# A change to a kernel

A Trainium2 kernel in Tile. Each change is traced through the code before it is run; then its result is given, and at the end why.

## The inputs

From the reference program:

~~~python
kernel_name = 'mk_adj_preln_d4_adj_128_24b017'
~~~

The reference program's inputs, by name, type and shape:

~~~text
x: float32 [2708, 128]
adj: float32 [2708, 2708]
L0_gnn_W1: float32 [128, 128]
L0_gnn_b1: float32 [128]
L0_gnn_W2: float32 [128, 128]
L0_gnn_b2: float32 [128]
L1_gnn_W: float32 [128, 128]
L1_gnn_a: float32 [1, 256]
L2_gnn_W_self: float32 [128, 128]
L2_gnn_W_neigh: float32 [128, 128]
L3_gnn_kernel: float32 [128, 128]
L3_gnn_bias: float32 [128]
~~~

## The kernel

This version passes the check below. Parts that the changes do not touch are left out, as marked.

~~~python
from contextlib import ExitStack
import concourse.bass as bass
import concourse.tile as tile
from concourse.ap import dram_disjoint_views
from concourse import mybir
from concourse.masks import make_identity
from concourse._compat import with_exitstack
F32 = mybir.dt.float32
U32 = mybir.dt.uint32
BF16 = mybir.dt.bfloat16
AF = mybir.ActivationFunctionType
ALU = mybir.AluOpType
AX = mybir.AxisListType
PSUM = bass.MemoryType.PSUM
DRAM = bass.MemoryType.DRAM
P = 128
TOPK = 4
PER = P - 3
BIG = float(2**23)
@with_exitstack
def kernel_body(
    ctx: ExitStack,
# ... lines 23 to 36 left out
):
    nc = tc.nc
    N, D = x.shape
    assert D == P
    T = -(-N // P)
    TAIL = N - (T - 1) * P
    KBS = [(k0, min(512, N - k0)) for k0 in range(0, N, 512)]
    NKB = len(KBS)
    GROUPS = [(t, min(t + 4, T)) for t in range(0, T, 4)]
    L0_RES = 5
    TAIL_RES = 6
    def width(t):
        return TAIL if t == T - 1 else P
    def cols(t):
        return slice(t * P, t * P + width(t))
    consts = ctx.enter_context(tc.tile_pool(name="consts", bufs=1))
    keep = ctx.enter_context(tc.tile_pool(name="keep", bufs=1))
    small = ctx.enter_context(tc.tile_pool(name="small", bufs=2))
    lay = ctx.enter_context(tc.tile_pool(name="lay", bufs=1))
    big_open = ExitStack()
    big = big_open.enter_context(tc.tile_pool(name="big", bufs=4))
    dram = ctx.enter_context(tc.tile_pool(name="dram", bufs=1, space=DRAM))
    ps_s = ctx.enter_context(tc.tile_pool(name="ps_s", bufs=2, space=PSUM))
    ps_a = ctx.enter_context(tc.tile_pool(name="ps_a", bufs=1, space=PSUM))
    def pin(ins):
        return tc.keep_in_program_order(ins)
    class Ordered:
        def __init__(self, engine):
            self.engine = engine
        def __getattr__(self, name):
            return lambda *a, **k: pin(getattr(self.engine, name)(*a, **k))
# ... lines 68 to 70 left out
    def chunk(i):
        if i in resident:
            return resident[i]
        if i >= T - pools["n"]:
            c = resident[i] = pools["res"].tile([P, N + 1], F32, name=f"res{i}")
        else:
            c = big.tile([P, N + 1], F32, name="chunk", tag="big")
        pin(nc.sync.dma_start(c[: width(i), :N], adjT[i * P : i * P + width(i), :]))
        if i == T - 1:
            pools["apart"] = True
        return c
    def last_rows():
        pools["apart"] = False
        for g in range(1, 4):
            pin(
                nc.sync.dma_start(
                    resident[T - 1][32 * g : 32 * g + TAIL, :N], adjT[(T - 1) * P :, :]
                )
            )
    def spread(y, queue):
        for g in range(1, 4):
            queue.dma_start(y[32 * g : 32 * g + TAIL, T - 1, :], y[:TAIL, T - 1, :])
    COLS = [(0, 2), (2, 4), (4, 8), (8, 12), (12, 16), (16, 20), (20, T)]
    HELD = 29
    AGAIN = 12
    LAST_ROWS = 16
    BANKWISE = 18
    rows_open = ExitStack()
    l0 = ExitStack()
    kept = l0.enter_context(tc.tile_pool(name="l0_kept", bufs=1))
    first_pass = ExitStack()
    blocks = first_pass.enter_context(tc.tile_pool(name="blocks", bufs=1, side="right"))
    held = blocks.tile([P, HELD, 512], F32, name="held")
    tail = blocks.tile([P, N], F32, name="tail")
    xs = keep.tile([P, T, D], F32, name="xs")
    nc.vector.memset(xs[:, T - 1, :], 0.0)
    def load_x(t0, t1):
        pin(
            nc.sync.dma_start(
                xs[:, t0:t1, :], x[t0 * P : t1 * P, :].rearrange("(t p) f -> p t f", p=P)
            )
        )
# ... lines 113 to 115 left out
    def take(i, b):
        if i < BANKWISE and free_late and not (b == 1 and len(free) > T - 1 - BANKWISE):
            return free_late.pop(0)
        return free.pop(0)
    def give(i, b):
        box, k = places.pop((i, b))
        (free if box is held else free_late).append((box, k))
# ... lines 123 to 126 left out
        runs = []
# ... lines 128 to 135 left out
        for box, k, tiles in runs:
# ... lines 137 to 144 left out
    def load_uppers(c):
        t0, t1 = COLS[c]
        e = t1 * P
        for i in range(t0, min(t1, T - 1)):
            r = slice(i * P, (i + 1) * P)
            if i < LAST_ROWS:
                u = uppers[i] = big.tile([P, N + 1], F32, name="upper", tag="big")
                pin(nc.sync.dma_start(u[:, e:N], adjT[r, e:]))
                if i >= AGAIN:
                    pin(nc.sync.dma_start(u[:, :512], adjT[r, :512]))
                continue
            if i == LAST_ROWS:
                uppers["last"] = big.tile([P, N + 1], F32, name="upper", tag="big")
            o = KBS[-1][1] * (i - LAST_ROWS)
            pin(nc.sync.dma_start(uppers["last"][:, o : o + KBS[-1][1]], adjT[r, KBS[-1][0] :]))
            places[i, 0] = box, k = take(i, 0)
            pin(nc.sync.dma_start(box[:, k, :], adjT[r, :512]))
    def load_tail(g):
        pin(nc.sync.dma_start(tail[32 * g : 32 * g + TAIL, :], adjT[(T - 1) * P :, :]))
    for t0, t1 in ((0, 4), (4, 12), (12, T - 1)):
        load_x(t0, t1)
    pin(nc.sync.dma_start(xs[:TAIL, T - 1, :], x[(T - 1) * P :, :]))
    load_columns(0)
    load_tail(0)
    load_uppers(0)
    load_columns(1)
    ident = consts.tile([P, P], F32, name="ident")
    make_identity(nc, ident)
    ones = consts.tile([P, P], F32, name="ones")
    nc.vector.memset(ones, 1.0)
    ln_eps = consts.tile([P, 1], F32, name="ln_eps")
    nc.vector.memset(ln_eps, 1e-5)
    d2_eps = consts.tile([P, 1], F32, name="d2_eps")
    nc.vector.memset(d2_eps, 1e-10)
    def load_w(name, w):
        t = consts.tile([P, P], F32, name=name)
        nc.gpsimd.dma_start(t, w)
        return t
    def load_b(name, b):
        t = consts.tile([P, P], F32, name=name)
        nc.gpsimd.dma_start(t, bass.AP(tensor=b.tensor, offset=b.offset, ap=[[0, P], [1, P]]))
        return t
    w1, w2 = load_w("w1", l0_w1), load_w("w2", l0_w2)
# ... lines 188 to 191 left out
    a_nat = consts.tile([P, 2], F32, name="a_nat")
    with nc.allow_non_contiguous_dma(reason="256 elements"):
        nc.gpsimd.dma_start(
            a_nat, bass.AP(tensor=l1_a.tensor, offset=l1_a.offset, ap=[[1, P], [P, 2]])
        )
    ident_b = consts.tile([P, P], BF16, name="ident_b")
    nc.vector.tensor_copy(ident_b, ident)
    ones_b = consts.tile([P, P], BF16, name="ones_b")
    nc.vector.memset(ones_b, 1.0)
    node_id = consts.tile([P, T], F32, name="node_id")
    nc.gpsimd.iota(node_id, [[P, T]], base=0, channel_multiplier=1, allow_small_or_imprecise_dtypes=True)
    behind = consts.tile([P, T], F32, name="behind")
    nc.gpsimd.iota(behind[:, : T - 1], [[-P, T - 1]], base=N - P + 1, channel_multiplier=0, allow_small_or_imprecise_dtypes=True)
    nc.vector.memset(behind[:, T - 1 :], 1.0)
    forty = consts.tile([P, 1], F32, name="forty")
    nc.vector.memset(forty, 40.0)
    tri = consts.tile([P, P], BF16, name="tri")
    nc.gpsimd.affine_select(
        out=tri, in_=ones_b, pattern=[[-1, P]], compare_op=ALU.is_ge, fill=0.0, base=0, channel_multiplier=1
    )
    pick = ident[:, 0:2]
    minus_b = consts.tile([P, 32], BF16, name="minus_b")
    nc.vector.memset(minus_b, -1.0)
    order_d = dram.tile([P * T, 2], F32, name="order_d")
    nowhere = consts.tile([P, T, 2], F32, name="nowhere")
    nc.vector.memset(nowhere[:, :, 0:1], 1e6)
    nc.vector.memset(nowhere[:, :, 1:2], -1e5)
    nc.vector.memset(nowhere[0:1, 0, 0:1], 0.0)
    nc.vector.memset(nowhere[0:1, 0, 1:2], 88.0)
    source = consts.tile([P, 2], F32, name="source")
    nc.vector.tensor_scalar(
        source[:, 0:1], ident[:, 2:3], -1.0, 1.0, op0=ALU.mult, op1=ALU.add
    )
    nc.vector.tensor_scalar(source[:, 1:2], source[:, 0:1], -1.0, None, op0=ALU.mult)
    nc.gpsimd.dma_start(order_d.rearrange("(p t) c -> p t c", t=T), nowhere)
    LAST = -(-(N - (T - 1) * PER + 4) // 16) * 16
    HALF = KBS[NKB // 2][0]
    table = dram.tile([P * (T - 1) + LAST, N], F32, name="table")
    knot_at = dram.tile([T * PER, 1], F32, name="knot_at")
    turn = [0]
    def evacuate(dst, src):
        turn[0] ^= 1
        if turn[0]:
            nc.vector.tensor_copy(dst, src)
        else:
            nc.scalar.copy(dst, src)
    def acc(b):
        return ps_a.tile([P, 512], F32, name=f"acc{b}")
    def warm(p, n):
        for _ in range(n):
            pin(
                nc.tensor.matmul(
                    p, ident_b, ident_b[:, None, :].to_broadcast([P, 4, P]), start=True, stop=True
                )
            )
    def span(g):
        return slice(GROUPS[g][0] * P, min(GROUPS[g][1] * P, N))
    def layernorm_relu(dst, g):
        t0, t1 = GROUPS[g]
        n = t1 - t0
        st = small.tile([P, 4, 6], F32, name="ln_st")
        mv = small.tile([P, 4, 2], F32, name="ln_mv")
        rs = small.tile([P, 4], F32, name="ln_rs")
        for t in range(t0, t1):
            nc.vector.bn_stats(st[:, t - t0, :], xs[:, t, :])
            nc.vector.bn_aggr(mv[:, t - t0, :], st[:, t - t0, :])
        root = nc.scalar.activation(rs[:, :n], mv[:, :n, 1], AF.Sqrt, bias=ln_eps)
        nc.vector.reciprocal(rs[:, :n], rs[:, :n])
        nm = small.tile([P, 4], F32, name="ln_nm")
# ... lines 261 to 263 left out
        for t in range(t0, t1):
            o = t - t0
            nc.scalar.activation(
# ... lines 267 to 269 left out
                scale=rs[:, o : o + 1],
                bias=nm[:, o : o + 1],
            )
        return root
    def scale_nodes(dst, src, v, t0, t1):
        nc.vector.tensor_tensor(
            dst[:, t0:t1, :],
            src[:, t0:t1, :],
            v[:, t0:t1, None].to_broadcast([P, t1 - t0, D]),
            ALU.mult,
        )
    def inv_sqrt(name, v):
        r = small.tile([P, T], F32, name=name + "_s")
        nc.scalar.activation(r, v, AF.Sqrt)
        d = keep.tile([P, T], F32, name=name)
        nc.vector.reciprocal(d, r)
        return d
    def transposed(dst, src, g, copy=evacuate):
        t0, t1 = GROUPS[g]
        p = ps_s.tile([P, 512], F32, name="ps")
        for t in range(t0, t1):
            o = (t - t0) * P
            nc.tensor.transpose(
                p[:, o : o + width(t)], src[: width(t), t, :], ident[: width(t), : width(t)]
            )
        copy(dst[:, span(g)], p[:, : span(g).stop - span(g).start])
    def node_product(srcT, w, g, use, behind=False):
        t0, t1 = GROUPS[g]
        p = ps_s.tile([P, 4, P], F32, name="ps")
# ... lines 299 to 309 left out
    def aggregate(y, done, more=None, kept=0, back=1, first=1):
        out = [acc(b) for b in range(NKB)]
        last = T - pools["n"]
        def product(i, b):
            k0, n = KBS[b]
            r = slice(32 * (b % 4), 32 * (b % 4) + TAIL) if i == T - 1 else slice(0, P)
            nc.tensor.matmul(
                out[b][:, :n],
                y[r, i, :],
                chunk(i)[r, k0 : k0 + n],
                start=(i == 0),
                stop=(i == T - 2),
            )
# ... lines 323 to 347 left out
    NG = len(GROUPS)
    degs = keep.tile([P, T], F32, name="degs")
    nc.vector.memset(degs, 1.0)
    h0 = lay.tile([P, T, D], F32, name="h0", tag="Z")
    h0T = lay.tile([P, N], F32, name="h0T", tag="T")
    y1 = lay.tile([P, T, D], F32, name="y1", tag="Y")
    hw2 = lay.tile([P, T, D], F32, name="hw2", tag="H")
# ... lines 355 to 357 left out
    def normed0(g):
        t0, t1 = GROUPS[g]
        n = t1 - t0
        st = small.tile([P, 4, 6], F32, name="ln_st")
        mv = small.tile([P, 4, 2], F32, name="ln_mv")
        rs = small.tile([P, 4], F32, name="ln_rs")
        nm = small.tile([P, 4], F32, name="ln_nm")
# ... lines 365 to 386 left out
    def turned0(g):
        t0, t1 = GROUPS[g]
        p = acc(g % 2)
        for t in range(t0, t1):
            o = (t - t0) * P
            pe.transpose(
                p[:, o : o + width(t)], h0[: width(t), t, :], ident[: width(t), : width(t)]
            )
        return p
    def weighted0(g):
        t0, t1 = GROUPS[g]
        for x_, (dst, w) in enumerate(((y1, w1), (hw2, w2))):
# ... lines 399 to 408 left out
    quarters = consts.tile([P, 1], F32, name="quarters")
# ... lines 410 to 412 left out
    totals = lay.tile([P, N], F32, name="totals", tag="U")
    dinv = keep.tile([P, T], F32, name="dinv")
    root = small.tile([P, T], F32, name="dinv_s")
    sums = {}
    SUMMED = 3
    def ones_sum(c, i):
        if c not in sums:
            sums[c] = ps_s.tile([P, 512], F32, name="ps")
# ... lines 421 to 433 left out
    def finish(c):
        t0, t1 = COLS[c]
        p = ps_s.tile([P, 512], F32, name="ps")
# ... lines 437 to 458 left out
    def add(dst, src):
        dve.tensor_tensor(dst, dst, src, ALU.add)
# ... lines 461 to 473 left out
    def add_columns(c):
        t0, t1 = COLS[c]
        b, o = t0 // 4, P * (t0 % 4)
        e = min(t1 * P, N)
        for i in range(t0, T - 1):
            box, k = places[i, b]
            add(totals[:, t0 * P : e], box[:, k, o : o + e - t0 * P])
    begun = set()
    s1 = []
    def product(i, b, last=False):
        if not s1:
            s1.extend(acc(x_) for x_ in range(NKB))
        k0, n = KBS[b]
# ... lines 487 to 504 left out
        for x_, (lhs, rhs, o) in enumerate(parts_):
# ... lines 506 to 531 left out
    for n_, tag in enumerate("ZT"):
        more = lay.tile([P, 5, 512], F32, name=f"more{n_}", tag=tag)
        free_late.extend((more, k) for k in range(5))
    AHEAD = {0: 2, 1: 2, 2: 3, 3: 4, 4: 4}
# ... lines 536 to 548 left out
        for x_, (i, b) in enumerate(steps):
# ... lines 550 to 570 left out
    for x_, (i, b) in enumerate(steps):
# ... lines 572 to 574 left out
    uT = lay.tile([P, N], F32, name="u1T", tag="U")
    z = lay.tile([P, T, D], F32, name="z", tag="Z")
    zT = lay.tile([P, N], F32, name="zT", tag="T")
    sq = keep.tile([P, T, 1], F32, name="sq")
    parts = [kept.tile([P, 4, 4, 32], BF16, name=f"parts{i}") for i in range(2)]
    for v in parts:
        nc.vector.memset(v, 0.0)
    rest = kept.tile([P, T, 2], F32, name="rest")
    sq_rows = kept.tile([P, N], BF16, name="sq_rows")
    nc.vector.memset(z[:, T - 1, :], 0.0)
    def make_z(t, p):
        w = width(t)
        nc.vector.scalar_tensor_tensor(
            z[:w, t, :], p, dinv[:w, t : t + 1], b1[:w, :], op0=ALU.mult, op1=ALU.add
        )
    def z_natural(g):
        t0, t1 = GROUPS[g]
        p = ps_s.tile([P, 4, P], F32, name="ps")
        for t in range(t0, t1):
            pe.transpose(p[: width(t), t - t0, :], uT[:, cols(t)], ident)
        for t in range(t0, t1):
            make_z(t, p[: width(t), t - t0, :])
        zv = z[:, t0:t1, :]
        nc.vector.scalar_tensor_tensor(zv, zv, 0.1, zv, op0=ALU.mult, op1=ALU.max)
        for t in range(t0, t1):
            junk = small.tile([P, D], F32, name="junk")
            nc.scalar.activation(junk, z[:, t, :], AF.Square, accum_out=sq[:, t, :])
    def z_turned(g):
        t0, t1 = GROUPS[g]
        p = ps_s.tile([P, 512], F32, name="ps")
# ... lines 605 to 614 left out
        def four(v):
            return v.to_broadcast([P, n, 4])
# ... lines 617 to 638 left out
    BANKS = (NKB - 1, *range(NKB - 1))
    for x_ in range(NKB + 3):
# ... lines 641 to 650 left out
    res_rows = rows_open.enter_context(tc.tile_pool(name="rows", bufs=1, side="right"))
    res = l0.enter_context(tc.tile_pool(name="l0_res", bufs=1))
# ... lines 653 to 656 left out
    top_v = res.tile([P, T, 8], F32, name="top_v")
    top_i = res.tile([P, T, 8], U32, name="top_i")
    LATE = T - 5
    strips = []
    nc.vector.memset(top_v[:, T - 1, :], 0.0)
    def strip(t):
        if t in (LATE, T - 2, T - 1):
            i = T - L0_RES + (LATE, T - 2, T - 1).index(t)
            return res_rows.tile([P, N + 1], F32, name=f"strip{t}", tag=f"res{i}")[:, :N]
        if t > LATE:
            return lay.tile([P, N], F32, name=f"strip{t}", tag="UZ"[t - LATE - 1])
        return big.tile([P, N + 1], F32, name="strip", tag="big")[:, :N]
# ... lines 669 to 698 left out
    near_u = res.tile([P, T, TOPK], U32, name="near_u")
    near_t = small.tile([P, T, TOPK], U32, name="near_t")
    def row_numbers(w, t0, t1):
        i, q, u = (v[:w, t0:t1, :TOPK] for v in (top_i, near_t, near_u))
        nc.vector.tensor_scalar(q, i, 7, None, op0=ALU.logical_shift_right)
        nc.vector.tensor_scalar(u, i, 127, None, op0=ALU.bitwise_and)
        nc.vector.scalar_tensor_tensor(u, u, float(T), q, op0=ALU.mult, op1=ALU.add)
    def find_last(t):
        w = width(t)
        pin(nc.vector.max_index(top_i[:w, t, :], top_v[:w, t, :], strips[t][:w, :]))
    sim = res.tile([P, T, TOPK], F32, name="sim")
# ... lines 710 to 714 left out
    pin(nc.vector.tensor_scalar(sim, sim, 0.0, None, op0=ALU.max))
    nc.scalar.activation(sim, sim, AF.Ln, bias=d2_eps)
    nc.scalar.activation(sim, sim, AF.Exp, scale=0.5)
    nc.scalar.activation(sim, sim, AF.Exp, scale=-0.5)
    row_numbers(P, 0, LATE)
    deg2 = small.tile([P, T, 1], F32, name="deg2")
    pin(nc.vector.tensor_reduce(deg2, sim, AX.X, ALU.add))
    deg2s = small.tile([P, T], F32, name="deg2s")
    pin(nc.vector.tensor_tensor(deg2s, deg2[:, :, 0], degs, ALU.add))
    dinv2 = keep.tile([P, T], F32, name="dinv2")
    nc.scalar.activation(deg2s, deg2s, AF.Ln)
    nc.scalar.activation(dinv2, deg2s, AF.Exp, scale=-0.5)
    warm(acc(5), 16)
    y2 = lay.tile([P, T, D], F32, name="y2", tag="Y")
    ydr = dram.tile([P * T, D], F32, name="ydr")
# ... lines 730 to 748 left out
    wgT = consts.tile([P, P], F32, name="wgT")
    wga = consts.tile([P, 2], F32, name="wga")
    rep = consts.tile([P, P], F32, name="rep")
    wrow = consts.tile([P, P], F32, name="wrow")
    p = ps_s.tile([P, 512], F32, name="ps")
    pin(nc.tensor.transpose(p[:, :P], wg, ident))
    nc.vector.tensor_copy(wgT, p[:, :P])
    p = ps_s.tile([P, 512], F32, name="ps")
# ... lines 757 to 765 left out
    simd = res.tile([P, T, TOPK], F32, name="simd")
# ... lines 767 to 769 left out
    near_p = res.tile([P, 1], U32, name="near_p")
    simd_p = res.tile([P, 1], F32, name="simd_p")
# ... lines 772 to 776 left out
    four_w = res.tile([P, 32], F32, name="four_w")
# ... lines 778 to 780 left out
    def gathered(idx):
        g = res.tile([P, D], F32, name="gath", bufs=23)
        nc.gpsimd.indirect_dma_start(
            out=g[: idx.shape[0], :],
            out_offset=None,
            in_=ydr[:, :],
            in_offset=bass.IndirectOffsetOnAxis(ap=idx, axis=0),
        )
        return g
    def last_near():
        g = gathered(near_p)
        dve.tensor_scalar(four_w, four_w, simd_p, None, op0=ALU.mult)
        p = ps_s.tile([P, 512], F32, name="ps")
        pe.matmul(p[:TAIL, :P], four_w[:, :TAIL], g, start=True, stop=True)
        return p
    def add_near(t, engine=nc.vector):
        for k in range(TOPK):
            g = gathered(near_u[:, t, k : k + 1])
            engine.scalar_tensor_tensor(
                xs[:, t, :],
                g,
                simd[:, t, k : k + 1],
                xs[:, t, :],
                op0=ALU.mult,
                op1=ALU.add,
            )
            engine = nc.vector if engine is nc.vector else dve
    def vec(name, n=T, dt=F32):
        return keep.tile([P, n], dt, name=name)
    u2T = lay.tile([P, N], F32, name="u2T", tag="U")
    h1 = lay.tile([P, T, D], F32, name="h1", tag="H")
    hT = lay.tile([P, N], F32, name="h1T", tag="T")
    row_all = lay.tile([P, N], F32, name="row_all", tag="Z")
# ... lines 814 to 816 left out
    def add_l0(t, p):
        w = width(t)
        nc.vector.scalar_tensor_tensor(
            xs[:w, t, :], p, dinv2[:w, t : t + 1], xs[:w, t, :], op0=ALU.mult, op1=ALU.add
        )
    def to_x1(g, s2):
        k0, n = KBS[g]
        nc.scalar.copy(u2T[:, k0 : k0 + n], s2[g][:, :n])
        node_product(u2T, None, g, add_l0)
    own = keep.tile([P, T, P], BF16, name="own", tag="own")
    r_ps = []
    def terms(g):
        t0, t1 = GROUPS[g]
        k0, n = KBS[g]
# ... lines 831 to 833 left out
        p = ps_s.tile([P, 512], F32, name="ps")
# ... lines 835 to 841 left out
    def row_sums(g):
        t0, t1 = GROUPS[g]
        prod = res.tile([P, 4, D], F32, name="prod")
        dve.tensor_tensor(
            prod[:, : t1 - t0, :],
            h1[:, t0:t1, :],
            wrow[:, None, :].to_broadcast([P, t1 - t0, D]),
            ALU.mult,
        )
        return prod
    def natural(g, prod):
        t0, t1 = GROUPS[g]
        e = min(t1, T - 1)
        dve.tensor_reduce(r_nat[:, t0:e], prod[:, : e - t0, :], AX.X, ALU.add)
        if e < t1:
            dve.tensor_reduce(
                r_nat[:TAIL, e:t1], prod[:TAIL, e - t0 : t1 - t0, :], AX.X, ALU.add
            )
    def as_row(g):
        t0, t1 = GROUPS[g]
        k0, n = KBS[g]
        p = ps_s.tile([P, 512], F32, name="ps")
        for t in range(t0, t1):
            w = width(t)
            o = (t - t0) * P
            pe.transpose(
                p[:, o : o + w], r_nat[:w, t : t + 1].to_broadcast([w, P]), ident[:w, :w]
            )
        return act.copy(row_all[:, k0 : k0 + n], p[:, :n])
    c_ps = []
    def column_terms(g):
        if not c_ps:
            c_ps.append(acc(1))
        for t in range(*GROUPS[g]):
            pin(
                nc.tensor.matmul(
                    c_ps[0][: width(t), t : t + 1], hT[:, cols(t)], wga[:, 0:1], start=True, stop=True
                )
            )
    def own_tiles(g):
        t0, t1 = GROUPS[g]
        for c0, c1, w in ((t0, min(t1, T - 1), P), (max(t0, T - 1), t1, TAIL)):
            n = c1 - c0
            if n <= 0:
                continue
            rows_ = row_all[:w, c0 * P : c0 * P + n * w].rearrange("p (t f) -> p t f", f=w)
            mine = r_nat[:w, c0:c1, None].to_broadcast([w, n, w])
            o = own[:w, c0:c1, :w]
            pin(nc.vector.tensor_tensor(o, rows_, mine, ALU.is_equal))
            nc.vector.tensor_tensor(o, o, tri[:w, None, :w].to_broadcast([w, n, w]), ALU.mult)
    late = {0: (15,), 1: (16,), 2: (17,), 3: (18,)}
    complete = []
    def done_l0(g, s2):
        if g >= NG - 2:
            complete.append(s2[g])
            return
        to_x1(g, s2)
        layernorm_relu(h1, g)
        for t in late[g]:
            add_near(t, dve)
        if g:
            terms(g - 1)
        if g == 2:
            own_tiles(0)
# ... lines 906 to 911 left out
        k0, n = KBS[g]
        act.copy(u2T[:, k0 : k0 + n], s2[:, :n])
    for g in (E4, E5):
        p = ps_s.tile([P, 4, P], F32, name="ps")
# ... lines 916 to 918 left out
    def x1(g):
        for t in range(*GROUPS[g]):
            w = width(t)
            dve.scalar_tensor_tensor(
                xs[:w, t, :],
                turned[g - E4][:w, t - GROUPS[g][0], :],
                dinv2[:w, t : t + 1],
                xs[:w, t, :],
                op0=ALU.mult,
                op1=ALU.add,
            )
    stats = {
        g: tuple(
            small.tile([P, 4, *n], F32, name="ln_" + name)
# ... lines 933 to 936 left out
    def moments(t):
        st, mv, _, _ = stats[t // 4]
        dve.bn_stats(st[:, t % 4, :], xs[:, t, :])
        dve.bn_aggr(mv[:, t % 4, :], st[:, t % 4, :])
    def roots(g):
        _, mv, rs, _ = stats[g]
        n = GROUPS[g][1] - GROUPS[g][0]
        act.activation(rs[:, :n], mv[:, :n, 1], AF.Sqrt, bias=ln_eps)
# ... lines 945 to 988 left out
    l1 = ExitStack()
    flags = l1.enter_context(tc.tile_pool(name="l1_flags", bufs=3))
    spare = l1.enter_context(tc.tile_pool(name="l1_spare", bufs=1))
    row_turn = [0]
    def rowtile(name):
        i = row_turn[0]
        row_turn[0] = (i + 1) % L0_RES
        return res_rows.tile([P, N + 1], F32, name=name, tag=f"res{T - L0_RES + i}")
    cnt = (acc(2), acc(3))
    PAD = KBS[-1][1] % 32
    r = 32 * ((NKB - 1) % 4)
    nc.vector.memset(cnt[-1][r : r + 32, KBS[-1][1] : KBS[-1][1] + 32 - PAD], 0.0)
    def node_max(name, v, p):
        hi = small.tile([P, 1], F32, name="hi_n")
        nc.vector.tensor_reduce(hi, v, AX.X, ALU.max)
        nc.tensor.matmul(p, hi.to_broadcast([P, P]), ident, start=True, stop=True)
        top = vec(name, 1)
        nc.vector.tensor_reduce(top, p, AX.X, ALU.max)
        return top
    rmax = node_max("rmax", r_nat, r_ps[0][:, 256:384])
# ... lines 1009 to 1011 left out
    nc.vector.tensor_scalar(r_n, r_nat, rmax, None, op0=ALU.subtract)
    w_n = vec("w_n")
    with tc.issue_after(exps.ins):
        nc.scalar.activation(w_n, r_n, AF.Exp, scale=0.01)
    pay = keep.tile([P, T, 2], F32, name="pay")
# ... lines 1017 to 1021 left out
    seen = lay.tile([P, N], BF16, name="seen", tag="H")
    apart = dram_disjoint_views(order_d[:, :], T)
    tot = [ps_s.tile([P, 512], F32, name="ps") for _ in range(2)]
    QUARTER = N // 4
    SPLIT = QUARTER // 2
    assert N % 4 == 0
    def place(t):
# ... lines 1029 to 1031 left out
        def count(c0, c1, what, mask, start, stop):
            b = c0 // 512
            g = 32 * (b % 4)
            nc.tensor.matmul(
                cnt[b // 4][g : g + 32, c0 - 512 * b : c1 - 512 * b],
                what[:w, :32],
                mask,
                start=start,
                stop=stop,
            )
        mk = flags.tile([P, N], BF16, name="mask")
# ... lines 1043 to 1059 left out
        for b, (k0, n) in enumerate(KBS):
# ... lines 1061 to 1064 left out
    def places_of(b):
# ... lines 1066 to 1068 left out
        mine = spare.tile([P, 4, 32], F32, name="mine", bufs=2)
# ... lines 1070 to 1092 left out
    def total_chunk(t, n):
        if t in resident:
            return resident.pop(t)
        if n < 2 or n > 10:
            tag = "YU"[n % 2]
            c = lay.tile([P, N], F32, name="chunk" + tag, tag=tag)
        elif n < 6:
            c = big.tile([P, N + 1], F32, name="chunk", tag="big")
        else:
            c = rowtile("chunk")
        w = width(t)
        pin(nc.sync.dma_start(c[:w, :N], adjT[t * P : t * P + w, :]))
        return c
    def total(x_):
        t = todo[x_]
        w = width(t)
        c = early.pop(t, None) or total_chunk(t, x_ - len(here))
        for half in range(2):
            for g in range(4):
                k0 = QUARTER * g + SPLIT * half
                n = (SPLIT, QUARTER - SPLIT)[half]
                nc.tensor.matmul(
                    tot[half][32 * g : 32 * g + 32, :n],
                    w_n[:w, t : t + 1].to_broadcast([w, 32]),
                    c[:w, k0 : k0 + n],
                    start=(x_ == 0),
                    stop=(x_ == T - 1),
                )
    early = {todo[len(here) + n]: total_chunk(todo[len(here) + n], n) for n in range(2)}
    def node_terms():
        for g in range(E4 - 1, NG):
            column_terms(g)
        nc.vector.tensor_copy(c_nat[:, : T - 1], c_ps[0][:, : T - 1])
        nc.vector.tensor_copy(c_nat[:TAIL, T - 1 :], c_ps[0][:TAIL, T - 1 : T])
        cmax = node_max("cmax", c_nat, c_ps[0][:, 384:512])
        nc.vector.tensor_scalar(cmx, cmax, rmax, -1.0, op0=ALU.add, op1=ALU.mult)
        c_n = vec("c_n")
        nc.vector.tensor_scalar(c_n, c_nat, rmax, None, op0=ALU.add)
        nc.vector.tensor_scalar(hb, c_n, 0.0, -0.495, op0=ALU.max, op1=ALU.mult)
        nc.scalar.activation(s_n, c_n, AF.Exp, scale=0.99)
        nc.scalar.activation(sig, hb, AF.Exp)
    cmx = vec("cmx", 1)
    s_n, sig, hb = vec("s_n"), vec("sig"), vec("hb")
    done = 0
    for t in range(T):
# ... lines 1138 to 1144 left out
        if 1 <= t <= len(here) + 4 or t in (16, 19):
            total(done)
            done += 1
    for x_ in range(done, T):
        total(x_)
    assert not resident
    sg = lay.tile([P, N], BF16, name="sg", tag="H")
    signs = vec("signs")
    nc.vector.memset(signs[:, T - 1 :], 0.0)
    def signs_of(t):
        w = width(t)
        pin(
            nc.scalar.activation(
                sg[:w, :],
                row_all[:w, :],
                AF.Sign,
                bias=c_nat[:w, t : t + 1],
                accum_out=signs[:w, t : t + 1],
            )
        )
    for t in range(5):
        signs_of(t)
    srtT = keep.tile([T, P, 2], F32, name="srtT")
    nc.vector.memset(srtT[:, :2, 0:1], 1e6)
    nc.vector.memset(srtT[:, :2, 1:2], -1e5)
    for a_, e_, c in ((1, 1 + T * PER, slice(3, P)), (0, T * PER, slice(2, 3))):
        nc.gpsimd.dma_start(
            srtT[:, c, :],
            order_d[a_:e_, :].rearrange("(t f) c -> t f c", f=PER)[:, : c.stop - c.start, :],
        )
    FROM = P - 2
    p = acc(0)
    pin(nc.tensor.transpose(p[:FROM, :T], srtT[:, 2:, 0], ident[:T, :T]))
    pin(nc.tensor.transpose(p[:, T : 2 * T], srtT[:, :, 1], ident[:T, :T]))
    src_u, rs = vec("src_u", dt=U32), vec("rs")
    nc.vector.tensor_copy(src_u[:FROM, :], p[:FROM, :T])
    l1.close()
    moving = {}
    tots = keep.tile([P, QUARTER], F32, name="tots", tag="own")
    def fetch(t):
        m = moving[t] = big.tile([P, N + 1], F32, name="mov", tag="big")
        if t == 0:
            dve.memset(m[0:1, :N], 0.0)
        for c in (slice(0, HALF), slice(HALF, N)) if t == 0 else (slice(0, N),):
            pin(
                nc.gpsimd.indirect_dma_start(
                    out=m[2:, c],
                    out_offset=None,
                    in_=adjT[:, :],
                    in_offset=bass.IndirectOffsetOnAxis(ap=src_u[:FROM, t : t + 1], axis=0),
                    element_offset=c.start,
                    bounds_check=N - 1,
                    oob_is_err=False,
                )
            )
# ... lines 1200 to 1202 left out
    for half in range(2):
        x0 = tots[:, SPLIT * half : (SPLIT, QUARTER)[half]]
        act.copy(x0, tot[half][:, : x0.shape[1]])
        dve.scalar_tensor_tensor(x0, x0, 0.0, x0, op0=ALU.is_equal, op1=ALU.add)
    for g in range(4):
        pin(
            nc.sync.dma_start(
                moving[0][1:2, QUARTER * g : QUARTER * (g + 1)], tots[32 * g : 32 * g + 1, :]
            )
        )
    wk = vec("wk")
    nc.vector.scalar_tensor_tensor(wk, degs, 0.0, w_n, op0=ALU.not_equal, op1=ALU.mult)
    pw, nw, kn = vec("pw"), vec("nw"), vec("kn")
    nc.scalar.activation(pw, rs, AF.Exp)
    nc.scalar.activation(nw, rs, AF.Exp, scale=0.01)
    nc.vector.tensor_scalar(kn, rs, cmx, None, op0=ALU.max)
    nc.scalar.activation(kn, kn, AF.Exp, scale=-0.99)
    dve.tensor_scalar(pw, pw, source[:, 0:1], pick[:, 0:1], op0=ALU.mult, op1=ALU.add)
    dve.tensor_scalar(nw, nw, source[:, 1:2], pick[:, 1:2], op0=ALU.mult, op1=ALU.add)
    wt = lay.tile([P, T, P], F32, name="wt", tag="U")
    nc.vector.tensor_copy(wt[:, :, 0], pw)
    nc.vector.tensor_copy(wt[:, :, 1], nw)
    def weights(g):
        t0, t1 = GROUPS[g]
        p = ps_s.tile([P, 512], F32, name="ps")
        for t in range(t0, t1):
            o = (t - t0) * P
            pe.matmul(
                p[:, o : o + P], kn[:, t : t + 1].to_broadcast([P, P]), ident, start=True, stop=True
            )
        for t in range(t0, t1):
            o = (t - t0) * P
            act.activation(
                wt[:, t, 2:],
                p[:, o + 2 : o + P],
                AF.Relu,
                scale=pw[:, t : t + 1],
                bias=nw[:, t : t + 1],
            )
    weights(0)
    warm(acc(5), 14)
    xw = lay.tile([P, T, D], F32, name="xw", tag="Y")
    def weighted(g):
        t0, t1 = GROUPS[g]
        p = ps_s.tile([P, 4, P], F32, name="ps")
        for t in range(t0, t1):
            pe.matmul(p[: width(t), t - t0, :], hT[:, cols(t)], wg, start=True, stop=True)
        for a_, e_, n in ((t0, min(t1, T - 1), P), (max(t0, T - 1), t1, TAIL)):
            if a_ < e_:
                dve.tensor_copy(xw[:n, a_:e_, :], p[:n, a_ - t0 : e_ - t0, :])
    at_row = keep.tile([T, PER], F32, name="at_row")
    dve.tensor_scalar(at_row, srtT[:, 2 : 2 + PER, 1], cmx[:T, :], None, op0=ALU.max)
    act.activation(at_row, at_row, AF.Exp, scale=-0.99)
    pin(nc.sync.dma_start(knot_at.rearrange("(t f) c -> t (f c)", f=PER), at_row))
    q, ahead_of = vec("q"), vec("ahead_of")
    pair_u, knot_u = vec("pair_u", dt=U32), vec("knot_u", dt=U32)
    around = keep.tile([P, T, 2], F32, name="around")
    dve.memset(around, 1.0)
    def row_places(t0, t1):
        q_, a_ = q[:, t0:t1], ahead_of[:, t0:t1]
        dve.tensor_scalar(q_, signs[:, t0:t1], 0.5, N / 2 - 0.25, op0=ALU.mult, op1=ALU.add)
        dve.tensor_scalar(q_, q_, BIG, None, op0=ALU.add)
        dve.tensor_scalar(q_, q_, -BIG, None, op0=ALU.add)
        dve.tensor_copy(knot_u[:, t0:t1], q_)
        dve.tensor_scalar(a_, q_, PER // 2 + 1.0, 1.0 / PER, op0=ALU.add, op1=ALU.mult)
        dve.tensor_scalar(a_, a_, BIG, None, op0=ALU.add)
        dve.tensor_scalar(a_, a_, -BIG, None, op0=ALU.add)
        dve.scalar_tensor_tensor(q_, a_, 3.0, q_, op0=ALU.mult, op1=ALU.add)
        dve.tensor_scalar(pair_u[:, t0:t1], q_, -1.0, None, op0=ALU.add)
    def knots_around(t):
        w = width(t)
        pin(
            nc.gpsimd.indirect_dma_start(
                out=around[:w, t, :],
                out_offset=None,
                in_=knot_at[:, :],
                in_offset=bass.IndirectOffsetOnAxis(ap=knot_u[:w, t : t + 1], axis=0),
            )
        )
    def make_knots(t):
        m = moving.pop(t)
        o = rowtile("knots")
        p = [acc(b) for b in range(NKB)]
        for b, (k0, n) in enumerate(KBS):
            pe.matmul(p[b][:, :n], wt[:, t, :], m[:, k0 : k0 + n], start=True, stop=True)
        for b, (k0, n) in enumerate(KBS):
            (dve.tensor_copy if b % 2 else act.copy)(o[:, k0 : k0 + n], p[b][:, :n])
            if t < T - 1:
                dve.tensor_copy(moving[t + 1][:2, k0 : k0 + n], o[:2, k0 : k0 + n])
        n = P if t < T - 1 else LAST
        for c in (slice(0, HALF), slice(HALF, N)) if t in (0, T - 2, T - 1) else (slice(0, N),):
            pin(nc.sync.dma_start(table[t * P : t * P + n, c], o[:n, c]))
    BATCHES = {3: (0, 8), 11: (8, 16), 17: (16, T)}
    near = []
    for t in range(T):
        if t + 3 < T:
            fetch(t + 3)
        for _ in range(min(len(near), 3)):
            knots_around(near.pop(0))
        make_knots(t)
# ... lines 1303 to 1308 left out
            weights(t // 4 + 1)
        if t % 3 == 2 and t // 3 < NG:
            weighted(t // 3)
        if t == T - 4:
            dve.tensor_scalar(row_all, row_all, rmax, 0.99, op0=ALU.subtract, op1=ALU.mult)
            act.activation(row_all, row_all, AF.Exp, bias=forty)
    assert not near
    inv_s, hb40 = vec("inv_s"), vec("hb40")
    act.activation(inv_s, hb, AF.Exp, scale=2.0, bias=forty)
    dve.tensor_scalar(hb40, hb, -1.0, -40.0, op0=ALU.mult, op1=ALU.add)
    kap, sca, gap = vec("kap"), vec("sca"), vec("gap")
    dve.tensor_tensor(gap, around[:, :, 1], around[:, :, 0], ALU.subtract)
    dve.tensor_scalar(gap, gap, 1e-37, None, op0=ALU.max)
    dve.reciprocal(gap, gap)
    dve.tensor_tensor(sca, s_n, around[:, :, 0], ALU.subtract)
    dve.tensor_tensor(sca, sca, gap, ALU.mult)
    dve.tensor_scalar(sca, sca, 1e-25, 1.0, op0=ALU.max, op1=ALU.min)
    dve.reciprocal(kap, sca)
    dve.tensor_scalar(kap, kap, -1.0, None, op0=ALU.add)
    dve.tensor_tensor(sca, sca, sig, ALU.mult)
    rows_open.close()
    big_open.close()
    big = ctx.enter_context(tc.tile_pool(name="big", bufs=5))
    between = ExitStack()
    pairs = between.enter_context(tc.tile_pool(name="pairs", bufs=3, side="right"))
    pools.clear()
    pools.update(n=TAIL_RES)
    py = [acc(b) for b in range(NKB)]
    rows, attention = {}, {}
    def gather(t):
        w = width(t)
        r = rows[t] = pairs.tile([P, 2, N], F32, name="pair", tag="pair")
        pin(
            nc.gpsimd.indirect_dma_start(
                out=r[:w].rearrange("p a n -> p (a n)"),
                out_offset=None,
                in_=table[:, :],
                in_offset=bass.IndirectOffsetOnAxis(ap=pair_u[:w, t : t + 1], axis=0),
            )
        )
    ORDER = [T - 1, *range(T - 1)]
    def cuts(t):
        if t == T - 2:
            return [slice(0, 1024), slice(1024, 2048), slice(2048, N)]
        return [slice(0, N)]
    def divided(t):
        w = width(t)
        r = rows.pop(t)
        at = attention[t] = big.tile([P, N + 1], F32, name="att", tag="big")
        for c in cuts(t):
            dve.scalar_tensor_tensor(
                at[:w, c], r[:w, 0, c], kap[:w, t : t + 1], r[:w, 1, c], op0=ALU.mult, op1=ALU.add
            )
    def inverted(t):
        w = width(t)
        at = attention[t]
        for c in cuts(t):
            act.activation(at[:w, c], at[:w, c], AF.Ln, scale=sca[:w, t : t + 1])
            act.activation(at[:w, c], at[:w, c], AF.Exp, scale=-1.0, bias=hb40[:w, t : t + 1])
    def weighed(t):
        w = width(t)
        at = attention.pop(t)
        for c in cuts(t):
            dve.scalar_tensor_tensor(
                at[:w, c],
                row_all[:w, c],
                inv_s[:w, t : t + 1],
                at[:w, c],
                op0=ALU.max,
                op1=ALU.mult,
            )
        for b, (k0, n) in enumerate(KBS):
            pe.matmul(
                py[b][:, :n],
                xw[:w, t, :],
                at[:w, k0 : k0 + n],
                start=(t == ORDER[0]),
                stop=(t == ORDER[-1]),
            )
    for t in ORDER[:3]:
        gather(t)
    for x_, t in enumerate(ORDER):
        divided(t)
        if x_ + 3 < T:
            gather(ORDER[x_ + 3])
        inverted(t)
        if x_:
            weighed(ORDER[x_ - 1])
    for i in range(3):
        resident[i] = chunk(i)
    weighed(ORDER[-1])
    between.close()
    tl = ctx.enter_context(ExitStack())
    pools.update(res=tl.enter_context(tc.tile_pool(name="t_res", bufs=1)))
    yT = lay.tile([P, N], F32, name="yT", tag="U")
    attended = lay.tile([P, T, D], F32, name="attended", tag="Y")
    for b, (k0, n) in enumerate(KBS):
        evacuate(yT[:, k0 : k0 + n], py[b][:, :n])
    def attend(t, p):
        w = width(t)
        nc.vector.tensor_scalar(attended[:w, t, :], p, wk[:w, t : t + 1], None, op0=ALU.mult)
        if t == T - 1:
            spread(attended, nc.gpsimd)
    def ahead(step, lead):
        def more(i):
            if i == 0:
                for g in range(min(lead + 1, NG)):
                    step(g)
            elif i % 4 == 0 and i // 4 + lead < NG:
                step(i // 4 + lead)
        return more
    rdeg = keep.tile([P, T], F32, name="rdeg")
    nc.vector.tensor_scalar(rdeg, degs, 1.0, None, op0=ALU.max)
    nc.vector.reciprocal(rdeg, rdeg)
    u3T = lay.tile([P, N], F32, name="u3T", tag="U")
    h2 = lay.tile([P, T, D], F32, name="h2", tag="H")
    h2T = lay.tile([P, N], F32, name="h2T", tag="T")
    def add_x(t, p):
        w = width(t)
        nc.vector.tensor_tensor(xs[:w, t, :], p, xs[:w, t, :], ALU.add)
    def to_h2(g, s3):
        k0, n = KBS[g]
        evacuate(u3T[:, k0 : k0 + n], s3[g][:, :n])
        node_product(u3T, None, g, add_x)
        layernorm_relu(h2, g)
        if g == NG - 1:
            spread(h2, nc.gpsimd)
# ... lines 1436 to 1438 left out
    def own(i):
        if i % 2 == 0 and 4 <= i < 4 + 2 * NG:
            g = (i - 4) // 2
            transposed(h2T, h2, g)
            node_product(h2T, ws, g, add_x)
    u4T = lay.tile([P, N], F32, name="u4T", tag="U")
    h3 = lay.tile([P, T, D], F32, name="h3", tag="Y")
    def add_l2(t, p):
        w = width(t)
        nc.vector.scalar_tensor_tensor(
            xs[:w, t, :], p, rdeg[:w, t : t + 1], xs[:w, t, :], op0=ALU.mult, op1=ALU.add
        )
    def to_h3(g, s4):
        k0, n = KBS[g]
        evacuate(u4T[:, k0 : k0 + n], s4[g][:, :n])
        node_product(u4T, wn, g, add_l2)
        layernorm_relu(h3, g)
        if g == NG - 1:
            spread(h3, nc.gpsimd)
    aggregate(h2, to_h3, own)
    u5T = lay.tile([P, N], F32, name="u5T", tag="Z")
    def add_l3(t, p):
        w = width(t)
        r = small.tile([P, D], F32, name="l3")
        nc.vector.tensor_tensor(r[:w, :], p, b3[:w, :], ALU.add)
        nc.vector.scalar_tensor_tensor(
            xs[:w, t, :], r[:w, :], 0.0, xs[:w, t, :], op0=ALU.max, op1=ALU.add
        )
        if t == T - 1:
            nc.sync.dma_start(out[t * P :, :], xs[:w, t, :])
        if t % 4 == 3 or t == T - 2:
            t0 = t - t % 4
            nc.sync.dma_start(
                out[t0 * P : (t + 1) * P, :].rearrange("(t p) f -> p t f", p=P),
                xs[:, t0 : t + 1, :],
            )
    def to_out(g, s5):
        k0, n = KBS[g]
        evacuate(u5T[:, k0 : k0 + n], s5[g][:, :n])
        node_product(u5T, w3, g, add_l3)
    aggregate(h3, to_out)
_INS = [
# ... lines 1481 to 1493 left out
def kernel(**inputs):
# ... lines 1495 to 1501 left out
    for name in _INS:
# ... lines 1503 to 1505 left out
        args.append(
            nc.dram_tensor(
# ... lines 1508 to 1510 left out
    o = nc.dram_tensor(
# ... lines 1512 to 1518 left out
~~~

## The check

Each version is built for the chip and then run in the instruction-level simulator with its race detector on. The run must end, and the outputs must be finite and agree with the reference within bounds. A version can fail by a data race, a semaphore race, a deadlock, NaN or inf, wrong values, a read of memory that it has not written, or a refusal by the build. The simulator fills memory that was never written with NaN and refuses most reads of bytes that still belong to an earlier tile. Tile gives a tile its slot at its first write; tiles of one tag take their slots in the order in which the code first writes them, while other ready work may be reordered; a deadlock over slots is found when the kernel is built.

## Change 1, to the kernel above

~~~diff
--- before.py
+++ after.py
@@ -1172,26 +1172,28 @@
             srtT[:, c, :],
             order_d[a_:e_, :].rearrange("(t f) c -> t f c", f=PER)[:, : c.stop - c.start, :],
         )
-    FROM = P - 2
     p = acc(0)
-    pin(nc.tensor.transpose(p[:FROM, :T], srtT[:, 2:, 0], ident[:T, :T]))
+    pin(nc.tensor.transpose(p[:, :T], srtT[:, :, 0], ident[:T, :T]))
     pin(nc.tensor.transpose(p[:, T : 2 * T], srtT[:, :, 1], ident[:T, :T]))
     src_u, rs = vec("src_u", dt=U32), vec("rs")
-    nc.vector.tensor_copy(src_u[:FROM, :], p[:FROM, :T])
-    l1.close()
+    nc.vector.tensor_copy(src_u, p[:, :T])
     moving = {}
+    below = spare.tile([P, 4, P], F32, name="below", tag="below")
+    for g in range(4):
+        dve.tensor_copy(below[:, g, :], ident[:, 32 * g : 32 * g + 1].to_broadcast([P, P]))
+    dve.memset(below[:, :, 0:1], 0.0)
     tots = keep.tile([P, QUARTER], F32, name="tots", tag="own")
     def fetch(t):
         m = moving[t] = big.tile([P, N + 1], F32, name="mov", tag="big")
         if t == 0:
-            dve.memset(m[0:1, :N], 0.0)
+            dve.memset(m[0:2, :N], 0.0)
         for c in (slice(0, HALF), slice(HALF, N)) if t == 0 else (slice(0, N),):
             pin(
                 nc.gpsimd.indirect_dma_start(
-                    out=m[2:, c],
+                    out=m[:, c],
                     out_offset=None,
                     in_=adjT[:, :],
-                    in_offset=bass.IndirectOffsetOnAxis(ap=src_u[:FROM, t : t + 1], axis=0),
+                    in_offset=bass.IndirectOffsetOnAxis(ap=src_u[:, t : t + 1], axis=0),
                     element_offset=c.start,
                     bounds_check=N - 1,
                     oob_is_err=False,
@@ -1204,12 +1206,6 @@
         x0 = tots[:, SPLIT * half : (SPLIT, QUARTER)[half]]
         act.copy(x0, tot[half][:, : x0.shape[1]])
         dve.scalar_tensor_tensor(x0, x0, 0.0, x0, op0=ALU.is_equal, op1=ALU.add)
-    for g in range(4):
-        pin(
-            nc.sync.dma_start(
-                moving[0][1:2, QUARTER * g : QUARTER * (g + 1)], tots[32 * g : 32 * g + 1, :]
-            )
-        )
     wk = vec("wk")
     nc.vector.scalar_tensor_tensor(wk, degs, 0.0, w_n, op0=ALU.not_equal, op1=ALU.mult)
     pw, nw, kn = vec("pw"), vec("nw"), vec("kn")
@@ -1283,8 +1279,20 @@
         m = moving.pop(t)
         o = rowtile("knots")
         p = [acc(b) for b in range(NKB)]
+        if t == 0:
+            for b, (k0, n) in enumerate(KBS):
+                for g in range(4):
+                    a_, e_ = max(k0, QUARTER * g), min(k0 + n, QUARTER * (g + 1))
+                    if a_ < e_:
+                        pe.matmul(
+                            p[b][:, a_ - k0 : e_ - k0],
+                            below[:, g, :],
+                            tots[:, a_ - QUARTER * g : e_ - QUARTER * g],
+                            start=(a_ == k0),
+                            stop=False,
+                        )
         for b, (k0, n) in enumerate(KBS):
-            pe.matmul(p[b][:, :n], wt[:, t, :], m[:, k0 : k0 + n], start=True, stop=True)
+            pe.matmul(p[b][:, :n], wt[:, t, :], m[:, k0 : k0 + n], start=(t > 0), stop=True)
         for b, (k0, n) in enumerate(KBS):
             (dve.tensor_copy if b % 2 else act.copy)(o[:, k0 : k0 + n], p[b][:, :n])
             if t < T - 1:
@@ -1309,9 +1317,6 @@
             weights(t // 4 + 1)
         if t % 3 == 2 and t // 3 < NG:
             weighted(t // 3)
-        if t == T - 4:
-            dve.tensor_scalar(row_all, row_all, rmax, 0.99, op0=ALU.subtract, op1=ALU.mult)
-            act.activation(row_all, row_all, AF.Exp, bias=forty)
     assert not near
     inv_s, hb40 = vec("inv_s"), vec("hb40")
     act.activation(inv_s, hb, AF.Exp, scale=2.0, bias=forty)
@@ -1326,6 +1331,9 @@
     dve.reciprocal(kap, sca)
     dve.tensor_scalar(kap, kap, -1.0, None, op0=ALU.add)
     dve.tensor_tensor(sca, sca, sig, ALU.mult)
+    dve.tensor_scalar(row_all, row_all, rmax, 0.99, op0=ALU.subtract, op1=ALU.mult)
+    act.activation(row_all, row_all, AF.Exp, bias=forty)
+    l1.close()
     rows_open.close()
     big_open.close()
     big = ctx.enter_context(tc.tile_pool(name="big", bufs=5))
@@ -1346,7 +1354,7 @@
                 in_offset=bass.IndirectOffsetOnAxis(ap=pair_u[:w, t : t + 1], axis=0),
             )
         )
-    ORDER = [T - 1, *range(T - 1)]
+    ORDER = [0, T - 1, *range(1, T - 1)]
     def cuts(t):
         if t == T - 2:
             return [slice(0, 1024), slice(1024, 2048), slice(2048, N)]
@@ -1365,18 +1373,20 @@
         for c in cuts(t):
             act.activation(at[:w, c], at[:w, c], AF.Ln, scale=sca[:w, t : t + 1])
             act.activation(at[:w, c], at[:w, c], AF.Exp, scale=-1.0, bias=hb40[:w, t : t + 1])
-    def weighed(t):
-        w = width(t)
-        at = attention.pop(t)
+    def limited(t):
+        w = width(t)
         for c in cuts(t):
             dve.scalar_tensor_tensor(
-                at[:w, c],
+                attention[t][:w, c],
                 row_all[:w, c],
                 inv_s[:w, t : t + 1],
-                at[:w, c],
+                attention[t][:w, c],
                 op0=ALU.max,
                 op1=ALU.mult,
             )
+    def weighed(t):
+        w = width(t)
+        at = attention.pop(t)
         for b, (k0, n) in enumerate(KBS):
             pe.matmul(
                 py[b][:, :n],
@@ -1388,14 +1398,19 @@
     for t in ORDER[:3]:
         gather(t)
     for x_, t in enumerate(ORDER):
+        if x_ == T - 1:
+            limited(ORDER[x_ - 1])
         divided(t)
         if x_ + 3 < T:
             gather(ORDER[x_ + 3])
         inverted(t)
+        if 0 < x_ < T - 1:
+            limited(ORDER[x_ - 1])
         if x_:
             weighed(ORDER[x_ - 1])
     for i in range(3):
         resident[i] = chunk(i)
+    limited(ORDER[-1])
     weighed(ORDER[-1])
     between.close()
     tl = ctx.enter_context(ExitStack())
~~~

### Trace

1. The diff in order.
 - The transpose of `srtT[:, :, 0]` and `src_u` go from 126 to 128 partitions, PSUM tile `acc(0)`.
 - `l1.close()` moves behind the knot loop. New SBUF tile `below` in `spare`, [P, 4, P] F32, 2048 bytes per partition.
 - `fetch` zeroes rows 0:2 of `moving[0]` and gathers into all 128 rows of every `m`.
 - Four sync DMAs from `tots` into row 1 of `moving[0]` go.
 - `make_knots(0)` gets matmuls of `below` with `tots` into `acc0..accN`, and the main matmul has `start=(t > 0)`.
 - The two `row_all` instructions move from `t == T - 4` to behind the loop.
 - `ORDER` becomes `[0, T - 1, 1, ...]`. The limit step is split from `weighed` into `limited`, placed differently at the end.

2. Sizes. The inputs and `N, D = x.shape` give N = 2708. Its limits (`N % 4 == 0`, tail of at most 32, six groups) fit: T = 22, TAIL = 20, QUARTER = 677, SPLIT = 338, six KBS with a last one of 148.

3. Are columns 0 and 1 of `srtT[:, :, 0]` written? `nc.vector.memset(srtT[:, :2, 0:1], 1e6)` writes them, and the DMAs write column 2 and columns 3 to 127 (125 of them). The transpose input is [22, 128], its output [128, 22] at columns 0:22, and the second transpose fills 22:44. The second one's start flag clears bits, not data. `src_u` is whole; rows 0 and 1 hold 1000000.

4. What does the gather do with rows 0 and 1? Index 1000000 exceeds `bounds_check=N - 1`, and `oob_is_err=False` drops the row. The kernel already relies on this: `nowhere` puts 1e6 in unused entries of `order_d`, and the last tile covers 2750 places for 2708 nodes. So rows 0:2 are not loaded. For t = 0 the memset of `m[0:2, :N]` comes first in program order and the gathers are ordered behind it as writes to the same bytes. For t = 1, 11 and 21, `dve.tensor_copy(moving[t + 1][:2, ...], o[:2, ...])` of the preceding trip writes both rows. Even if the gather touched them, that copy is traced after `fetch(t + 1)` and overlaps its destination, so Tile makes it wait. Every byte of rows 0:2 has a writer before the matmul.

5. Does that added wait close a cycle? `big` has 4 slots. In trip t the live tiles are t, t+1, t+2 and t+3; `fetch(t + 3)` needs the slot of t-1, whose last reader is the matmul of trip t-1. The copy in trip t waits for gather t+1, which was issued on the Pool queue in an earlier trip or before the loop. Nothing in gather t+1 depends on trip t. No cycle.

6. Is `below` the same weight as the lost row 1? For partition 1, `rs` is -1e5, so `pw` = 0 and `nw` = 0 × source + `pick[:, 1]` = 1. Then `wt[1, t, 0]` = 0, `wt[1, t, 1]` = 1, and columns 2 up are Relu(0 × kn + 1) = 1. `below[:, g, f]` is `ident[:, 32 * g]`, one at partition 32g for f ≥ 1, and the memset gives 0 at f = 0. The same row of weights, now picking partition 32g of `tots`. The zeroed row 1 in `moving[0]` adds nothing, so the total is counted once.

7. Is all of `tots` finite? All 128 partitions now enter the contraction, where zero times NaN would spoil it. `total` writes `tot[half][32 * g : 32 * g + 32, :n]` for g = 0..3, with n = 338 and 339; `tots` columns 0:338 and 338:677 come from these. All partitions and columns are written.

8. The written bits. Bank 0: g = 0 covers 0:512, start true. Bank 1: g = 0 covers 512:677 with start true, g = 1 covers 677:1024 with start false. Bank 3: 1536:2031, then 2031:2048. Bank 5: 2560:2708 from g = 3, start true since `a_ == k0`. By the Trainium skill's page on PSUM, the first one's start clears the bits of the whole bank over the quadrants written (M = 128, all four). The second piece finds clear bits and overwrites. The main matmul has start false at t = 0 and adds over all n columns, each with its bit set. From t = 1 start is true. Column offsets into `tots` at bank 3, g = 3 are 0:17, in range. PE writes land in issue order on the same page.

9. Do the removed DMAs take a needed wait away? They ordered `tots` before the matmul by way of `moving[0]`. Now the matmul reads `tots` directly, and Tile tracks that read after the pinned copy and the vector fix. `tots` shares tag `own` in `keep`, and no later tile of that tag is visible.

10. `below` itself: written by `dve.tensor_copy` from `ident` with a zero step, and by a memset, both SBUF fp32 and legal on VectorE. It lives in `spare`, still open. Closing order is `l1`, `rows_open`, `big_open`: `l1` is the last opened on its side, so the stack order holds.

11. Space. Is there room for 2048 bytes while `l1` is open? The visible `l1` tiles are masks of 3 × 5416 = 16248, `mine` 2 × 512 = 1024, and `below` 2048: 19320 bytes. In the earlier phase with the same `lay`, `big` and `rows`, `gath` alone takes 23 × 512 = 11776, `sq_rows` 5416, `parts` 2048, `prod` 2048, `top_v` and `top_i` 1408, and three [T, 4] tiles 1056: about 23700. The larger peak is the earlier one by about 4 KiB on visible lines; `place` and `places_of` are partly left out, so a full sum cannot be formed. The longer life of `l1` blocks nothing, because no pool opens before its new close.

12. `row_all` moved later. `signs_of` reads the unscaled rows; a later overwrite can only keep them longer. The first use of the scaled rows is `limited`, after the new place. Both instructions are pinned and tracked.

13. `ORDER`. Its length is 1 + 1 + 20 = 22, no tile twice. The start flag falls on t = 0 and stop on t = 20; each output has M = 128 whichever w is used, so the accumulation of 22 terms holds. Pairs have 3 slots: `gather(ORDER[3])` follows `divided(ORDER[0])`, the last reader of its slot.

14. Is each tile limited once and before its matmul? x_ = 1 limits ORDER[0]; x_ = 10 limits ORDER[9]; x_ = 20 limits ORDER[19]. At x_ = 21 the first line limits ORDER[20], whose `inverted` was in trip 20, and then `weighed` pops it. After the loop ORDER[21] is limited and weighed. None is missed or doubled. Attention tiles live at once: two, plus three chunks that take slots of tiles ORDER[17] to ORDER[19], already popped; five slots suffice.

15. Weighing. No step leads to a failure. The riskiest new access is the full-height gather over rows 0:2, closed by the memset of `srtT[:, :2, 0:1]` to 1e6 with `oob_is_err=False`; the split accumulation is closed by `start=(a_ == k0)`. What remains open is the unseen part of the `l1` space. The forecast is that the version passes.

Verdict before the run: it passes the check (chance of passing: 85 in 100).

### Result

The version passed the check. It also gave the right result on a Trainium2 chip.

## Why change 1 passed

A near version failed with a data race:

~~~text
PsumBankConflict: PSUM bank conflict (core 0): PE WRITE(acc1_3259) and the earlier PE WRITE(acc1_3259) both use PSUM bank 3, partitions 0-31, and nothing orders them: the earlier instruction is PE instruction #1453 and engine PE is only synchronized with PE instructions through #1419. PSUM collision: two Tensor Engine matmuls from different row tiles (stationary operands at SBUF partitions 0 and 32, tiling mode 32x128) write the same PSUM bank quadrant (partitions 0-127 and 0-127) without ordering. The PE array runs different row tiles of one tiling mode concurrently; on trn2 this is NRT error 1004 (PSUM_COLLISION) at 4 or more fp32 columns per matmul and silently wrong sums at 1-2 columns.
[cut]
~~~

From that version to this one:

~~~diff
--- before.py
+++ after.py
@@ -219,7 +219,4 @@
     nc.vector.memset(nowhere[0:1, 0, 0:1], 0.0)
     nc.vector.memset(nowhere[0:1, 0, 1:2], 88.0)
-    below = consts.tile([P, P], F32, name="below")
-    nc.vector.memset(below, 1.0)
-    nc.vector.memset(below[:, 0:1], 0.0)
     source = consts.tile([P, 2], F32, name="source")
     nc.vector.tensor_scalar(
@@ -1181,6 +1178,9 @@
     src_u, rs = vec("src_u", dt=U32), vec("rs")
     nc.vector.tensor_copy(src_u, p[:, :T])
-    l1.close()
     moving = {}
+    below = spare.tile([P, 4, P], F32, name="below", tag="below")
+    for g in range(4):
+        dve.tensor_copy(below[:, g, :], ident[:, 32 * g : 32 * g + 1].to_broadcast([P, P]))
+    dve.memset(below[:, :, 0:1], 0.0)
     tots = keep.tile([P, QUARTER], F32, name="tots", tag="own")
     def fetch(t):
@@ -1287,6 +1287,6 @@
                         pe.matmul(
                             p[b][:, a_ - k0 : e_ - k0],
-                            below[32 * g : 32 * g + 1, :],
-                            tots[32 * g : 32 * g + 1, a_ - QUARTER * g : e_ - QUARTER * g],
+                            below[:, g, :],
+                            tots[:, a_ - QUARTER * g : e_ - QUARTER * g],
                             start=(a_ == k0),
                             stop=False,
@@ -1334,4 +1334,5 @@
     dve.tensor_scalar(row_all, row_all, rmax, 0.99, op0=ALU.subtract, op1=ALU.mult)
     act.activation(row_all, row_all, AF.Exp, bias=forty)
+    l1.close()
     rows_open.close()
     big_open.close()
~~~

The most fragile place is the split accumulation in `make_knots(0)`. Two values of g can write one bank, for example `acc1`, which takes columns from g = 0 and g = 1.

The near version passed `below[32 * g : 32 * g + 1, :]` and `tots[32 * g : 32 * g + 1, ...]`, so g picked a row tile of the PE array. Its message names `acc1_3259` twice, "stationary operands at SBUF partitions 0 and 32, tiling mode 32x128". That fits the g = 0 and g = 1 pieces in one bank. The deciding rule comes from the message and also stands in the Trainium skill's PSUM page: different row tiles of one tiling mode may not write one bank quadrant unordered, and queue order does not order them.

Here `below[:, g, :]` and `tots[:, ...]` start at partition 0 and span 128 rows, so every matmul uses the whole array and program order suffices. g now selects by value: `ident[:, 32 * g : 32 * g + 1]` is one at partition 32g only, and the memset clears f = 0. The other `tots` rows enter times zero and are finite, since `total` fills all 32 partitions per g. `start=(a_ == k0)` clears the bank once, the second piece overwrites, and the main matmul with `start=(t > 0)` adds.

The trace in hindsight. The forecast was right. Steps 6 to 8 carried it: the one-hot weights, the finite `tots` rows and the written bits. Recounts agree: 3 × 677 = 2031, 19320 bytes against 23752, and 22 terms in `ORDER`. One clause of step 4 is loose: the 2750 places are those of all 22 tiles (22 × 125), not of the last tile alone, and nothing rests on it.

Step 8 leaves a gap. It closes write order with "PE writes land in issue order" and never asks which row tile each matmul uses. The same sentence would have cleared the near version, which raced. The closing condition is that both operands cover all 128 partitions.

Step 11 could not form the whole sum because `place` and `places_of` are partly left out. The result settles that the space suffices and that the gather over rows 0:2 does no harm.

To carry over. When several matmuls accumulate pieces into one PSUM bank quadrant, check the start partition and height of their stationary and moving operands: program order protects them when they share the full-height row tile, not when they sit in different row tiles of one tiling mode.
